# A change to a kernel

A Trainium2 kernel in raw Bass. Each change is traced through the code before it is run; then its result is given, and at the end why.

## The inputs

From the reference program:

~~~python
kernel_name = 'mk_macaron_d1_jaxref_r8_5af665'
~~~

The reference program's inputs, by name, type and shape:

~~~text
L0_attn_x: float32 [4, 512, 128]
L0_attn_Wq: float32 [128, 128]
L0_attn_bq: float32 [128]
L0_attn_Wk: float32 [128, 128]
L0_attn_bk: float32 [128]
L0_attn_Wv: float32 [128, 128]
L0_attn_bv: float32 [128]
L0_attn_Wp: float32 [128, 128]
L0_attn_bp: float32 [128]
L0_attn_Wo: float32 [128, 128]
L0_attn_bo: float32 [128]
L0_attn_u: float32 [1, 16, 1, 8]
L0_attn_v: float32 [1, 16, 1, 8]
L0_ffn_ln1_g: float32 [128]
L0_ffn_ln1_b: float32 [128]
L0_ffn_w1: float32 [512, 128]
L0_ffn_b1: float32 [512]
L0_ffn_ln2_g: float32 [512]
L0_ffn_ln2_b: float32 [512]
L0_ffn_w2: float32 [128, 512]
L0_ffn_b2: float32 [128]
~~~

## The kernel

This version passes the check below. Parts that the changes do not touch are left out, as marked.

~~~python
from contextlib import ExitStack
import numpy as np
import concourse.bass as bass
from concourse import mybir
F32 = mybir.dt.float32
F16 = mybir.dt.float16
U32 = mybir.dt.uint32
ALU = mybir.AluOpType
ACT = mybir.ActivationFunctionType
AX = mybir.AxisListType
B, S, D = 4, 512, 128
H, HP = 16, 8
HID = 512
NT = B * S // 128
HC = HID // 128
NI = 8
NQ = S // 4 // NI
NG = S // NI
KB = S // 32
EPS = 1e-5
SCALE = float(HP) ** -0.5
NP = NQ // 2
ZW = 2 * S - NI
ZB0 = S - NI + 2
STEPS = (27, 22)
TURN_STEPS = ({1: 1, 4: 2, 8: 3}, {0: 1, 3: 2, 6: 3})
XHAT1_STEPS = {12: 0, 16: 1, 19: 2, 22: 3}
TURN1_STEPS = {14: 0, 18: 1, 20: 2, 23: 3}
QK_STEPS = {17: 0, 20: 1, 22: 2, 24: 3}
QK_BANKS = ((0, 1), (0, 1), (4, 5), (0, 1))
VW = S + S // NI
V_GROUPS = 4 * B
V_EARLY = 6
LOADS_EVEN = 10
LOADS_ODD = 8
LOADS_POOL = 13
EARLY = 2 * HP
LOADS = 16
def macaron_kernel(nc, ins, out):
    x_d, w12_d, vectors_d, rows_d, wqkv_d, wo_d, wp_emb_d, ident_d = ins
    qs_dram = nc.dram_tensor("qs_scratch", (D, 2, 3, B * S), F16, kind="Internal").ap()
    qc_dram = nc.dram_tensor("qc_scratch", (H, B, 2, HP, 2, S), F16, kind="Internal").ap()
    kc_dram = nc.dram_tensor("kc_scratch", (H, B, 2, HP, 2, S), F16, kind="Internal").ap()
    z_dram = nc.dram_tensor("z_scratch", (D, 2, 3, 2 * S), F16, kind="Internal").ap()
    at_dram = nc.dram_tensor("attn_scratch", (H, HP, 16, 128), F32, kind="Internal").ap()
    with ExitStack() as ctx:
        def sb(name, shape, dt=F32):
            return ctx.enter_context(nc.sbuf_tensor(name, shape, dt))
        def sem(name):
            return ctx.enter_context(nc.semaphore(name))
# ... lines 51 to 55 left out
        w1T = sb("w1T", [128, HID], F16)
        w2c = sb("w2c", [128, HC, D + 1])
        mean16 = sb("mean16", [128, 1], F16)
        half_const = sb("half_const", [128, D])
        rows = sb("rows", [128, 2, D])
        wo_sb = sb("wo_sb", [128, D])
        vectors = sb("vectors", [128, 20])
        cols = sb("cols", [128, 32])
        minus_half = sb("minus_half", [128, 8])
        stat = sb("stat", [128, 4, 6])
        mv = sb("mv", [128, NT, 2])
        rs = sb("rs", [128, NT])
        gmean = sb("gmean", [128, NT])
# ... lines 69 to 79 left out
        v_diag = sb("v_diag", [128, 2, B * KB, 4, HP])
        sqsum = sb("sqsum", [128, 512])
        o_sb = sb("o_sb", [128, 2, 128])
        pairs = [ctx.enter_context(nc.psum_tensor(f"pair{i}", [128, 2, 512], F32)) for i in range(4)]
        ps = [pairs[i // 2][:, i % 2, :] for i in range(8)]
        pTf = pT[:, :, :, :].rearrange("p a q s -> p (a q s)")
        wq_sb, wk_sb, wv_sb, wp_sb = (pTf[:, 128 * n:128 * n + 128] for n in range(4))
        embT = pTf[:, 512:1024]
        wq_s = pTf[:, 2048:2176]
        w2g = pTf[:, 2176:2688].rearrange("p (c n) -> p c n", c=HC)
        w2b = pTf[:, 2688:3200].rearrange("p (c n) -> p c n", c=HC)
        pf = pTf[:, 3584:4096]
        half = pTf[:, 10240:14336].bitcast(F16).rearrange("p (a n) -> p a n", a=4)
# ... lines 93 to 122 left out
        vectors_in = sem("vectors_in")
        rows_in = sem("rows_in")
        pos_weights_in = sem("pos_weights_in")
        ident_in = sem("ident_in")
        qkv_weights_in = sem("qkv_weights_in")
        wo_in = sem("wo_in")
        step_ready = sem("step_ready")
        half_step_ready = sem("half_step_ready")
        gelu_b1_ready = sem("gelu_b1_ready")
        pivot_summed = sem("pivot_summed")
        pivot_ready = sem("pivot_ready")
        wq_scaled = sem("wq_scaled")
        ones_set = sem("ones_set")
# ... lines 136 to 151 left out
        ff = [{n: sem(f"{n}{f}") for n in ("hid", "gelu", "squared", "sq_summed", "sq_split", "sq_mean",
                                          "gmean", "gmean_sq", "gvar", "gvar_eps", "grstd", "ffn",
                                          "x_const", "x_new")}
              for f in range(2)]
# ... lines 156 to 161 left out
        v_mm = sem("v_mm")
        q_high = sem("q_high")
        q_split = sem("q_split")
        v_extended = sem("v_extended")
        k_high = sem("k_high")
        k_split = sem("k_split")
        k_split_last = sem("k_split_last")
        v_copied = [sem("v_copied_even"), sem("v_copied_odd")]
        bv_mm = sem("bv_mm")
        bo_ready = sem("bo_ready")
        z_out = sem("z_out")
        u_out = [sem(f"u_out{b}") for b in range(B)]
        k_out = sem("k_out")
        q_out = sem("q_out")
# ... lines 176 to 199 left out
        out_done = sem("out_done")
        def x_made(eng, f, t):
            if f == 0:
                eng.wait_ge(x_in[t // 4], 16)
            elif f == 1:
                eng.wait_ge(ff[0]["x_new"], t + 1)
            else:
                eng.wait_ge(x_attn, t // 4 + 1)
        block = ctx.enter_context(nc.Block())
        def sums(m):
            g, c = divmod(m, HC)
            return (HC - 1) * g + max(c, 1)
        def moments(g):
            return pairs[1 + g % 2]
        def out_tile(t):
            return moments(t // 4)[:, t % 4 // 2, t % 2 * (D + 1):(t % 2 + 1) * (D + 1)]
        def v_bank(n):
            return 2 + n % 2 if n < V_EARLY else 2 + (n - V_EARLY) % 4
        def v_groups(step):
            early = [k + 1 for k in QK_STEPS if QK_STEPS[k] < B - 1]
            if step in early:
                return range(2 * early.index(step), 2 * early.index(step) + 2)
            return range(V_EARLY, V_GROUPS) if step - 1 in QK_STEPS else ()
        def score_pair(n):
            return pairs[(0, 1, 3)[n % 3]]
        def slot_before(h, n):
            return h * NP + (n - 2) if n >= 3 else h * NP + ((6, 7, 5)[n] + 1 - NP)
        def v_tiles(n):
            return v_rep[:, 4 * n:4 * n + 4, :].rearrange("p a n -> p (a n)")
        SQ0 = 2 * (D + 1) + 2
        def ln_bank(f, g):
            return 6 + g % 2
        def by_row(n, dst, src):
            if n == 0:
                return (dst.rearrange("p (j i g) -> p j i g", j=4, i=NI),
                        src.rearrange("p (j g i) -> p j i g", j=4, i=NI))
            return dst.rearrange("p (i g) -> p i g", i=NI), src.rearrange("p (g i) -> p i g", i=NI)
        def stage_content(eng, h, par, b, done):
            rows32 = qc_dram.rearrange("h b a p d n -> h b (a p d) n")[h][b]
            dst = stage_c[32 * b:32 * b + 32, par, :].rearrange("r (j b m) -> r j b m", j=4, b=B)[:, :, b]
            eng.dma_start(dst, rows32.rearrange("r (j m) -> r j m", j=4)).then_inc(done, 16)
        def stage_keys(eng, h, par, done):
            eng.dma_start(stage_k[:, par, :], kc_dram.rearrange("h b a p d n -> h (b a p d) n")[h]).then_inc(done, 16)
        def first_keys(eng, b, done):
            c = slice(b * S, (b + 1) * S)
            for a in range(2):
                r = 32 * b + 16 * a
                eng.dma_start(stage_k[r:r + 16, 0, :], rep_ap(half[0:HP, 2 + a, c], [(0, 2), (1, S)]))\
                    .then_inc(done, 16)
        def stage_queries(eng, h, par, done, rows_i=range(NI)):
            q_rows = qs_dram.rearrange("(h p) t k n -> h (p t) k n", p=HP)[h]
            for ii in rows_i:
                i = NI - 1 - ii
                src = q_rows.rearrange("r k (b m) -> r (k b) m", b=B)[:, :, i * NG:(i + 1) * NG]
                dst = stage_q[16 * ii:16 * ii + 16, par, :, :].rearrange(
                    "r k (b m) -> r (k b) m", b=B)[:, :, i * NG:(i + 1) * NG]
                eng.dma_start(dst, src).then_inc(done, 16)
        def write_queries(eng, b, kind, r, done):
            rows = (rep_ap(vl[r, b, :], [(NG, 2), (1, S)]), rep_ap(vh[r, b, :], [(0, 2), (1, S)]),
                    rep_ap(vh[r, b, NG:], [(0, 2), (1, S)]))[kind]
            eng.dma_start(qs_dram[r, :, kind, b * S:(b + 1) * S], rows).then_inc(done, 16)
        def write_content(eng, b, h0, h1, done):
            c = slice(b * S, (b + 1) * S)
            for a in range(2):
                eng.dma_start(qc_dram[h0:h1, b, a].rearrange("h p d n -> h (p d n)"), half[HP * h0:HP * h1, 0:2, c])\
                    .then_inc(done, 16)
        def write_keys(eng, b):
            c = slice(b * S, (b + 1) * S)
            for a in range(2):
                eng.dma_start(kc_dram[:, b, a].rearrange("h p d n -> h (p d n)"),
                              rep_ap(half[:, 2 + a, c], [(0, 2), (1, S)])).then_inc(k_out, 16)
        def rep_ap(view, dims):
            return bass.AP(view.tensor, view.offset, [list(view.ap[0])] + [list(d) for d in dims])
        @block.sync
        def _(sp):
            xv = x_d.rearrange("b (t p) d -> b p t d", p=128)
            for b in range(B):
                sp.dma_start(x[:, 4 * b:4 * b + 4, :], xv[b]).then_inc(x_in[b], 16)
            sp.dma_start(pTf[:, 384:1024], wp_emb_d).then_inc(pos_weights_in, 16)
            sp.dma_start(pTf[:, 0:384], wqkv_d).then_inc(qkv_weights_in, 16)
            sp.dma_start(wo_sb[:, :], wo_d).then_inc(wo_in, 16)
            sp.wait_ge(pos_split, 2)
            for t, kind, src in ((0, 0, 0), (1, 0, 2), (0, 1, 0), (1, 1, 1), (0, 2, 2), (1, 2, 3)):
                sp.dma_start(z_dram[:, t, kind, :], zs[:, src, :]).then_inc(z_out, 16)
            def stage_pos(h, par):
                z_rows = z_dram.rearrange("(h p) t k n -> h (p t) k n", p=HP)[h]
                for kind, lo, hi in ((0, 0, ZW), (1, 0, S), (2, ZB0, ZW)):
                    zr = z_rows[:, kind, :]
                    src = bass.AP(zr.tensor, zr.offset + lo, [[1, NI]] + [list(zr.ap[0])] + [[1, hi - lo]])
                    sp.dma_start(stage_z[:, par, kind, lo:hi], src).then_inc(staged[par], 16)
# ... lines 290 to 328 left out
            def stage(h, par):
                stage_pos(h, par)
                for b in range(B):
                    stage_content(sp, h, par, b, staged[par])
                stage_keys(sp, h, par, staged[par])
                stage_queries(sp, h, par, staged[par])
            sp.wait_ge(scores_ready, NP)
            stage(2, 0)
            def send_o(h, par):
                sp.wait_ge(o_ready, h + 1)
                sp.dma_start(at_dram[h].rearrange("p j n -> j p n"),
                             o_sb[:, par, :]).then_inc(o_out[par], 16)
# ... lines 341 to 348 left out
            def read_o(h):
                sp.dma_start(attnT[HP * h:HP * h + HP, :], at_dram[h]).then_inc(attn_in, 16)
# ... lines 351 to 366 left out
        def _(pool):
# ... lines 368 to 377 left out
            def ln_rstd(f, g, groups=1):
                s = ln[f]
                tiles = slice(4 * g, 4 * (g + groups))
                var, r = mv[:, tiles, 1], rs[:, tiles]
                pool.wait_ge(s["mean"], tiles.stop)
                m, a = (1.0, EPS) if f == 1 else (1 + EPS, EPS * EPS)
                nc.gpsimd.tensor_scalar(r, var, m, a, ALU.mult, ALU.add).then_inc(s["rstd0_"], groups)
                pool.wait_ge(s["rstd0_"], g + groups)
                nc.gpsimd.tensor_tensor(r, r, minus_half[:, 0:4 * groups], ALU.pow).then_inc(s["rstd"], groups)
            def ln_low(f, g):
                s = ln[f]
                c = slice(g * 512, (g + 1) * 512)
                pool.wait_ge(s["xT"], 2 * g + 2)
                nc.gpsimd.tensor_tensor(xT_low[:, c], xT[:, c], xT_high[:, c], ALU.subtract)\
                    .then_inc(s["xT_low"], 1)
            def ffn(f):
                s = ff[f]
                for n in range(STEPS[f]):
                    if n in TURN_STEPS[f] and (f == 0 or n):
                        ln_low(2 * f, TURN_STEPS[f][n])
                    if n in (1, 3) and f == 0:
                        ln_rstd(2 * f, (1, 3).index(n) + 2)
                    g = (n - 2) // 4
                    if n % 4 == 2 and g < B:
                        pool.wait_ge(ln[2 * f]["xhat"], 4 * g + 4)
                        if n == 2 and f == 0:
                            pool.wait_ge(const_ready, 1)
                        part = x[:, 4 * g:4 * g + 4, :]
                        nc.gpsimd.tensor_tensor(part, part, rep_ap(half_const[:, :], [(0, 4), (1, D)]), ALU.add)\
                            .then_inc(s["x_const"], 1)
                    g = (n - 8) // 4
                    if n % 4 == 0 and 0 <= g < B:
                        r, v = grs[:, 4 * g:4 * g + 4], gvar[:, 4 * g:4 * g + 4]
                        pool.wait_ge(s["gvar"], g + 1)
                        nc.gpsimd.tensor_scalar(r, v, 0.0, EPS, ALU.max, ALU.add).then_inc(s["gvar_eps"], 1)
                        pool.wait_ge(s["gvar_eps"], g + 1)
                        nc.gpsimd.tensor_tensor(r, r, minus_half[:, 0:4], ALU.pow).then_inc(s["grstd"], 1)
                    if f == 1:
                        continue
                    if n % 4 == 1 and 0 <= (n - 9) // 4 < B:
                        ln_rstd(1, (n - 9) // 4)
                    if n - 1 in QK_STEPS:
                        b = QK_STEPS[n - 1]
                        pool.wait_ge(q_high, 2 * b + 1)
                        nc.gpsimd.tensor_copy(vh[:, b, S:VW], vh[:, b, 1:NG + 1]).then_inc(v_extended, 1)
                        pool.wait_ge(q_split, 2 * b + 1)
                        nc.gpsimd.tensor_copy(vl[:, b, S:VW], vl[:, b, 1:NG + 1]).then_inc(v_extended, 1)
                        if b < B - 1:
                            c = slice(b * S, (b + 1) * S)
                            pool.wait_ge(k_high, 2 * b + 2)
                            nc.gpsimd.tensor_tensor(kl[:, c], k_full, kh[:, c], ALU.subtract).then_inc(k_split, 1)
                        if b < B - 1:
                            pool.wait_ge(k_split, b + 1)
                            first_keys(pool, b, staged_pool)
                    if n in (22, 24, 26):
                        b = (22, 24, 26).index(n)
                        pool.wait_ge(u_out[b], 32)
                        stage_content(pool, 0, 0, b, staged_pool)
# ... lines 436 to 443 left out
            def spread_v(h, par):
                for quad in range(4):
                    q = slice(32 * quad, 32 * quad + 32)
                    pool.wait_ge(v_diag_ready, h * 4 + quad)
                    nc.gpsimd.tensor_copy(v_diag[q, par, :, quad, :],
                                          v_rep[q, :, bass.ds(h * HP, HP)]).then_inc(v_diag_ready, 1)
            nc.gpsimd.memset(v_diag[:, 1, :, :, :], 0.0).then_inc(v_diag_zero, 1)
            pool.wait_ge(v_diag_zero, 2)
            for par in range(2):
                pool.wait_ge(v_copied[par], V_GROUPS // 2)
            spread_v(0, 0)
            pool.wait_ge(q_out, 16 * 3 * B)
            stage_queries(pool, 1, 1, staged_second)
            spread_v(1, 1)
            pool.wait_ge(v_diag_ready, 8)
            pool.wait_ge(bo_ready, 1)
# ... lines 460 to 483 left out
        def _(act):
# ... lines 485 to 489 left out
            def ln_evac(f, g):
                s = ln[f]
                act.wait_ge(s["turned"], 4 * g + 4)
                c = slice(g * 512, (g + 1) * 512)
                src = ps[ln_bank(f, g)]
                if f == 1:
                    nc.scalar.activation(xT[:, c], src, ACT.Copy).then_inc(s["xT"], 1)
                else:
                    nc.scalar.activation(xT_high[:, c], src, ACT.Identity, scale=g1c, bias=lb1c)\
                        .then_inc(s["xT"], 1)
                    nc.scalar.activation(xT[:, c], src, ACT.Identity, scale=g1c, bias=lb1c)\
                        .then_inc(s["xT"], 1)
            def q_high_halves(b):
                if b == 0:
                    act.wait_ge(bias_cols_ready, 2)
                    act.wait_ge(z_out, 16 * 6)
                act.wait_ge(q_mm, b + 1)
                for n, (hi, bias) in enumerate(((vh[:, b, 0:S], qvc), (uh[:, b * S:(b + 1) * S], quc))):
                    dst, src = by_row(1 - n, hi, ps[QK_BANKS[b][0]])
                    nc.scalar.activation(dst, src, ACT.Identity, bias=bias).then_inc(q_high, 1)
            def k_high_half(b):
                act.wait_ge(k_mm, b + 1)
                nc.scalar.activation(kh[:, b * S:(b + 1) * S], ps[QK_BANKS[b][1]], ACT.Identity, bias=bkc).then_inc(k_high, 1)
                if b < B - 1:
                    if b:
                        act.wait_ge(k_split, b)
                    nc.scalar.activation(k_full, ps[QK_BANKS[b][1]], ACT.Identity, bias=bkc).then_inc(k_high, 1)
            def ffn(f):
                s = ff[f]
                for n in range(STEPS[f]):
                    g, c = divmod(n, HC)
                    if n < NT:
                        act.wait_ge(s["hid"], n + 1)
                        if g >= 2:
                            act.wait_ge(s["ffn"], 4 * (g - 1))
                        nc.scalar.activation(ge[:, n % 8, :], ps[n % 2], ACT.Gelu, scale=wstep[:, 0:1],
                                             bias=b1c[:, c:c + 1]).then_inc(s["gelu"], 1)
                    if n in TURN_STEPS[f]:
                        ln_evac(2 * f, TURN_STEPS[f][n])
                    m = n - 1
                    if 0 <= m < NT:
                        act.wait_ge(s["gelu"], m + 1)
                        if m == 0 and f == 0:
                            act.wait_ge(pivot_ready, 1)
                        if m >= 3:
                            act.wait_ge(s["sq_summed"], sums(m - 3))
                        nc.scalar.activation(sq[:, m % 3, :], ge[:, m % 8, :], ACT.Square,
                                             bias=minus_pivot).then_inc(s["squared"], 1)
                    if f == 1:
                        continue
                    if n == 5:
                        act.wait_ge(pos_mm, 1)
                        nc.scalar.activation(pf, ps[5], ACT.Identity, bias=bpc).then_inc(pos_f, 1)
                    if n in TURN1_STEPS:
                        ln_evac(1, TURN1_STEPS[n])
                    if n - 1 in QK_STEPS:
                        q_high_halves(QK_STEPS[n - 1])
                        k_high_half(QK_STEPS[n - 1])
                        if QK_STEPS[n - 1] == B - 1:
                            act.wait_ge(q_high, 2 * B - 1)
                            write_queries(act, B - 1, 1, slice(0, EARLY), q_first)
                            act.wait_ge(v_extended, 2 * B - 1)
                            write_queries(act, B - 1, 2, slice(0, EARLY), q_first)
                    for m in v_groups(n - 1):
                        if m % 2 == 0:
                            act.wait_ge(v_mm, m + 1)
                            nc.scalar.activation(v_tiles(m), ps[v_bank(m)], ACT.Copy).then_inc(v_copied[0], 1)
            act.wait_ge(vectors_in, 16)
            nc.scalar.activation(gelu_b1, b1c, ACT.Gelu).then_inc(gelu_b1_ready, 1)
            ln_evac(0, 0)
            act.wait_ge(tern_turned, 1)
            nc.scalar.activation(w1T[:, :], ps[0], ACT.Copy).then_inc(w1_ready, 1)
            ffn(0)
            def exp_tile(h, q):
                if q % 2 == 0:
                    act.wait_ge(max_ready, h * NP + (q // 2 + 1))
                    if not (isinstance(h, int) and h * NQ + q < 6):
                        act.wait_ge(pT_ready, slot_before(h, q // 2))
                nc.scalar.activation(probs[:, q % 6, :], score_pair(q // 2)[:, q % 2, :], ACT.Exp,
                                     bias=negmax[:, q % 8:q % 8 + 1],
                                     accum_out=rowsum[:, bass.ds(h * NQ + q, 1)]).then_inc(probs_ready, 1)
            def take_o(h, par, pair):
                act.wait_ge(av_ready, h + 1)
                if not (isinstance(h, int) and h < 2):
                    act.wait_ge(o_out[par], pair * 16)
                nc.scalar.activation(o_sb[:, par, :], ps[4 + par][:, 0:128], ACT.Copy).then_inc(o_ready, 1)
            for h in range(2):
                for q in range(NQ):
                    exp_tile(h, q)
            for h in range(2, 4):
                for q in range(NQ):
                    exp_tile(h, q)
                    if q == 3:
                        take_o(h - 2, h % 2, 0)
            with act.Fori(0, (H - 4) // 2) as it:
# ... lines 585 to 592 left out
            for b in (1, 3):
                for n in range(4):
                    act.wait_ge(rec_turned, n + 1)
                    nc.scalar.activation(
                        rec_tokens[:, b // 2, :].rearrange("p (j q i) -> p q j i", j=4, q=NQ)[:, 4 * n:4 * n + 4],
# ... lines 598 to 602 left out
        def _(dve):
            steps = [0]
            def chain(ins):
                ins.then_inc(dve_step, 1)
                steps[0] += 1
                dve.wait_ge(dve_step, steps[0])
            def ln_stats(f, g):
                s = ln[f]
                for t in range(4 * g, 4 * g + 4):
                    x_made(dve, f, t)
                    if t == 4 * g and (g or f):
                        dve.wait_ge(ln[f if g else f - 1]["mean"], 4 * g if g else NT)
                    nc.vector.bn_stats(stat[:, t % 4, :], x[:, t, :]).then_inc(s["stat"], 1)
                for t in range(4 * g, 4 * g + 4):
                    dve.wait_ge(s["stat"], t + 1)
                    nc.vector.bn_aggr(mv[:, t, :], stat[:, t % 4, :]).then_inc(s["mean"], 1)
            def ln_xhat(f, t):
                s = ln[f]
                dve.wait_ge(s["rstd"], t // 4 + 1)
                if t >= 4:
                    dve.wait_ge(s["turned"], t - 3)
                nc.vector.tensor_scalar(xh[:, t % 4, :], x[:, t, :], mv[:, t, 0:1], rs[:, t:t + 1],
                                        ALU.subtract, ALU.mult).then_inc(s["xhat"], 1)
            def ln_xhats(f, g):
                for t in range(4 * g, 4 * g + 4):
                    ln_xhat(f, t)
            def ternary(n, w):
                sc = wscale[:, n:n + 1]
                nc.vector.tensor_scalar(tmp_t[:, 0, :], w, sc, 0.5, ALU.mult, ALU.is_gt)
                chain(nc.vector.tensor_scalar(tmp_t[:, 1, :], w, sc, -0.5, ALU.mult, ALU.is_lt))
                nc.vector.tensor_tensor(tern[:, n, :], tmp_t[:, 0, :], tmp_t[:, 1, :], ALU.subtract)\
                    .then_inc(tern_ready, 1)
                dve.wait_ge(tern_ready, n + 1)
# ... lines 636 to 665 left out
            def centre_w2():
                dve.wait_ge(w2g_ready, 1)
                dve.wait_ge(w2_summed, 1)
                nc.vector.scalar_tensor_tensor(w2c[:, :, 0:D], rep_ap(ps[4][:, 0:D], [(0, HC), (1, D)]),
                                               -1.0 / HID, w2g, ALU.mult, ALU.add).then_inc(w2_ready, 1)
                dve.wait_ge(rows_in, 16)
                dve.wait_ge(const_summed, 1)
                nc.vector.scalar_tensor_tensor(half_const[:, :], b2_row, 0.5, ps[2][:, 0:D],
                                               ALU.mult, ALU.add).then_inc(const_ready, 1)
            def split_positions():
                dve.wait_ge(pos_f, 1)
                dve.wait_ge(zs_zero, 1)
                chain(nc.vector.tensor_copy(zs[:, 0, 0:S], pf))
                nc.vector.tensor_copy(zs[:, 2, S + 1:2 * S], zs[:, 0, 0:S - 1]).then_inc(pos_split, 1)
                chain(nc.vector.tensor_tensor(zs[:, 1, 0:S], pf, zs[:, 0, 0:S], ALU.subtract))
                nc.vector.tensor_copy(zs[:, 3, S + 1:2 * S], zs[:, 1, 0:S - 1]).then_inc(pos_split, 1)
            def query_biases():
                for dst, src in ((quc, uc), (qvc, vc)):
                    chain(nc.vector.tensor_tensor(dst, bqc, src, ALU.add))
                    nc.vector.tensor_scalar(dst, dst, SCALE, None, ALU.mult).then_inc(bias_cols_ready, 1)
                dve.wait_ge(qkv_weights_in, 16)
                nc.vector.tensor_scalar(wq_s, wq_sb, SCALE, None, ALU.mult).then_inc(wq_scaled, 1)
            def add_attention(b):
                dve.wait_ge(wo_mm, b + 1)
                dve.wait_ge(x_bo, B)
                nc.vector.tensor_tensor(x[:, 4 * b:4 * b + 4, :], x[:, 4 * b:4 * b + 4, :],
                                        ps[4 + b % 2].rearrange("p (t n) -> p t n", t=4), ALU.add)\
                    .then_inc(x_attn, 1)
            def ffn(f):
                s = ff[f]
                for n in range(STEPS[f]):
                    g = (n - 8) // 4
                    if n % 4 == 0 and 0 <= g < B:
                        cols4 = slice(4 * g, 4 * g + 4)
                        dve.wait_ge(s["ffn"], 4 * g + 4)
                        dve.wait_ge(s["sq_mean"], g + 1)
                        mean = moments(g)[:, :, 0:2 * (D + 1)].rearrange("p a (t n) -> p a t n", t=2)[:, :, :, D]
                        nc.vector.tensor_scalar(gmean[:, cols4].rearrange("p (a t) -> p a t", a=2), mean,
                                                minus_pivot, None, ALU.add).then_inc(s["gmean"], 1)
                        dve.wait_ge(s["gmean"], g + 1)
                        nc.vector.tensor_tensor(gmean[:, cols4], gmean[:, cols4], gmean[:, cols4], ALU.mult)\
# ... lines 707 to 721 left out
                        dve.wait_ge(s["sq_summed"], sums(m))
                        if g:
                            dve.wait_ge(s["sq_mean"], g)
                        nc.vector.tensor_copy(sq_high, sqsum[:, :]).then_inc(s["sq_split"], 1)
                        dve.wait_ge(s["sq_split"], 2 * g + 1)
                        nc.vector.tensor_tensor(sq_low, sqsum[:, :], sq_high, ALU.subtract).then_inc(s["sq_split"], 1)
                    g = (n - 9) // 4
                    if n % 4 == 1 and 0 <= g < B:
                        dve.wait_ge(s["grstd"], g + 1)
                        dve.wait_ge(s["x_const"], g + 1)
                        for t in range(4 * g, 4 * g + 4):
                            nc.vector.scalar_tensor_tensor(x[:, t, :], out_tile(t)[:, 0:D], grs[:, t:t + 1],
                                                           x[:, t, :], ALU.mult, ALU.add).then_inc(s["x_new"], 1)
                    if f == 1:
                        continue
                    if n in (3, 5):
                        ln_xhats(0, (n + 1) // 2)
                    if n == 3:
                        ln_stats(0, 3)
                    if n == 6:
                        split_positions()
                    if n == 7:
                        query_biases()
                    if n % 4 == 1 and 0 <= (n - 9) // 4 < B:
                        ln_stats(1, (n - 9) // 4)
                    if n in XHAT1_STEPS:
                        ln_xhats(1, XHAT1_STEPS[n])
                    if n - 1 in QK_STEPS:
                        q_low_halves(QK_STEPS[n - 1])
                        if QK_STEPS[n - 1] == B - 1:
                            k_low_half(B - 1)
                    for m in v_groups(n - 1):
                        if m % 2:
                            dve.wait_ge(v_mm, m + 1)
                            nc.vector.tensor_copy(v_tiles(m), ps[v_bank(m)]).then_inc(v_copied[1], 1)
            def q_low_halves(b):
                c = slice(b * S, (b + 1) * S)
                dve.wait_ge(q_high, 2 * b + 2)
                for n, (hi, lo, bias) in enumerate(((vh[:, b, 0:S], vl[:, b, 0:S], qvc), (uh[:, c], ul[:, c], quc))):
                    dst, src = by_row(1 - n, lo, ps[QK_BANKS[b][0]])
                    high = by_row(1 - n, hi, ps[QK_BANKS[b][0]])[0]
                    for j in range(4 if n else 1):
                        part = (slice(None), j) if n else (slice(None),)
                        ins = nc.vector.scalar_tensor_tensor(dst[part], src[part], bias, high[part],
                                                             ALU.add, ALU.subtract)
                    ins.then_inc(q_split, 1)
            def k_low_half(b):
                c = slice(b * S, (b + 1) * S)
                dve.wait_ge(k_high, 2 * b + 1)
                nc.vector.scalar_tensor_tensor(kl[:, c], ps[QK_BANKS[b][1]], bkc, kh[:, c], ALU.add, ALU.subtract)\
                    .then_inc(k_split_last, 1)
# ... lines 773 to 777 left out
            def row_max(h, n):
                dve.wait_ge(scores_ready, h * NP + (n + 1))
                nc.vector.tensor_reduce(negmax[:, 2 * n % 8:2 * n % 8 + 2], score_pair(n)[:, :, :], AX.X,
                                        ALU.max, negate=True).then_inc(max_ready, 1)
            def turn(h, par, n):
                dve.wait_ge(probs_ready, h * NQ + (2 * n + 2))
                if n == 0 and isinstance(h, int) and h == 1:
                    for b in range(B):
                        dve.wait_ge(u_out[b], 32)
                    dve.wait_ge(k_out, 32 * B)
                    dve.wait_ge(q_out, 16 * 3 * B)
                if n == 0 and not (isinstance(h, int) and h < 2):
                    dve.wait_ge(av_ready, h - 1)
                nc.vector.transpose(pT[:, par, 2 * n:2 * n + 2, :].rearrange("p a s -> p (a s)"),
                                    probs[:, 2 * n % 6:2 * n % 6 + 2, :].rearrange("p a s -> p (a s)"))\
                    .then_inc(pT_ready, 1)
            def head(h, par, first=False):
                for n in range(NP):
                    row_max(h, n)
                    if n >= 1:
                        turn(h, par, n - 1)
                    elif not first:
                        turn(h - 1, 1 - par, NP - 1)
# ... lines 801 to 817 left out
            def scale_attention(b):
                for n in range(4):
                    dve.wait_ge(rec_turned, n + 1)
                    r = ps[n].rearrange("p (q j b i) -> p b q j i", q=4, j=4, b=B)[:, b]
                    a = av[:, b, 4 * n:4 * n + 4]
                    ins = nc.vector.tensor_tensor(a, a, r, ALU.mult)
                ins.then_inc(attn_scaled, 1)
# ... lines 825 to 835 left out
        def _(pe):
# ... lines 837 to 840 left out
            def turn_weights(n, bank):
                pe.wait_ge(tern_ready, n + 1)
                for c in range(HC):
                    ins = nc.tensor.transpose(bank[:, c * 128:(c + 1) * 128],
                                              tern[:, n, c * 128:(c + 1) * 128], ident[:, :])
                ins.then_inc(tern_turned, 1)
            def ln_turn(f, t):
                s = ln[f]
                g = t // 4
                pe.wait_ge(s["xhat"], t + 1)
                if g >= 2:
                    pe.wait_ge(s["xT"], (g - 1) * (1 if f == 1 else 2))
                elif f == 1:
                    pe.wait_ge(ln[0]["xT"], 2 * B)
                nc.tensor.transpose(ps[ln_bank(f, g)][:, (t % 4) * 128:(t % 4 + 1) * 128], xh[:, t % 4, :],
                                    ident[:, :]).then_inc(s["turned"], 1)
            def mean_squares(s, g):
                pe.wait_ge(s["sq_split"], 2 * g + 2)
                for t in range(4):
                    k = slice(t * 128, (t + 1) * 128)
                    o = moments(g)[:, 0, SQ0 + t:SQ0 + t + 1]
                    mm(o, sq_high[:, k], mean16[:, :], start=True, stop=False)
                    ins = mm(o, sq_low[:, k], mean16[:, :], start=False, stop=True)
                ins.then_inc(s["sq_mean"], 1)
# ... lines 865 to 927 left out
            def q_product(b):
                pe.wait_ge(ln[1]["xT"], b + 1)
                if b == 0:
                    pe.wait_ge(wq_scaled, 1)
                    pe.wait_ge(qkv_weights_in, 16)
                    pe.wait_ge(ff[0]["gelu"], NT)
                elif b == 2:
                    pe.wait_ge(ff[0]["x_new"], NT)
                else:
                    pe.wait_ge(q_split, 2 * ((b + 1) // 2))
                mm(ps[QK_BANKS[b][0]], wq_s, xT[:, b * S:(b + 1) * S], start=True, stop=True).then_inc(q_mm, 1)
            def k_product(b):
                if b % 2:
                    pe.wait_ge(k_split, (b + 1) // 2)
                mm(ps[QK_BANKS[b][1]], wk_sb, xT[:, b * S:(b + 1) * S], start=True, stop=True).then_inc(k_mm, 1)
            def v_product(m):
                b, t = divmod(m, 4)
                if m == 0:
                    pe.wait_ge(ff[0]["x_new"], 3 * 4)
                elif m == V_EARLY:
                    pe.wait_ge(ff[0]["x_new"], NT)
                if m in (V_EARLY + 2, V_EARLY + 3):
                    pe.wait_ge(q_split, 2 * 3)
                    pe.wait_ge(k_split, 3)
                elif m >= V_EARLY + 4:
                    pe.wait_ge(v_copied[m % 2], m // 2 - 1)
                elif m >= 2:
                    pe.wait_ge(v_copied[m % 2], m // 2)
                for kq in range(4):
                    tokens = xT[:, b * S + 128 * t + 32 * kq:b * S + 128 * t + 32 * kq + 32]
                    for j in range(4):
                        ins = mm(ps[v_bank(m)][32 * j:32 * j + 32, kq * D:(kq + 1) * D], tokens, wv_sb,
                                 start=True, stop=True, skip_group_check=True)
                ins.then_inc(v_mm, 1)
            pe.wait_ge(ident_in, 16)
            for t in range(4):
# ... lines 964 to 967 left out
            pe.wait_ge(w1_ready, 1)
            ffn(0)
            pe.wait_ge(wo_in, 16)
            pe.wait_ge(vectors_in, 16)
            mm(ps[6][:, 0:D], rep_ap(bvc, [(0, D)]), wo_sb[:, :], start=True, stop=True).then_inc(bv_mm, 1)
            for par in range(2):
                pe.wait_ge(v_copied[par], V_GROUPS // 2)
            pe.wait_ge(bo_ready, 1)
            def scores(h, par, q):
                if not (isinstance(h, int) and h * NQ + q < 6):
                    pe.wait_ge(probs_ready, slot_before(h, q // 2) * 2 + (q % 2 - 1))
                bank = score_pair(q // 2)[:, q % 2, :]
                def rows(a, j):
                    return a.rearrange("k (b g) -> k b g", g=NG)[:, :, j * NQ + q]
                all_rows = stage_c[:, par, :].rearrange("k (m g) -> k m g", g=NQ)[:, :, q]
                for j in range(4):
                    mm(bank[32 * j:32 * j + 32, :], all_rows[:, 32 * j:32 * j + 32], stage_k[:, par, :],
                       start=True, stop=False, skip_group_check=True)
                for j in range(4):
                    a0 = 128 * j + NI * q
                    o = bank[32 * j:32 * j + 32, :]
                    m0 = S - NI - a0
                    mm(o, rows(stage_q[:, par, 0, :], j), stage_z[:, par, 0, m0:m0 + S], start=False,
                       stop=False, skip_group_check=True)
                for j in range(4):
                    a0 = 128 * j + NI * q
                    n = a0 + NI
                    m0 = S - NI - a0
                    mm(bank[32 * j:32 * j + 32, 0:n], rows(stage_q[:, par, 1, :], j),
                       stage_z[:, par, 1, m0:m0 + n], start=False, stop=False, skip_group_check=True)
                for j in range(4):
                    a0 = 128 * j + NI * q
                    m0 = S - NI - a0
                    ins = mm(bank[32 * j:32 * j + 32, a0 + 2:S], rows(stage_q[:, par, 2, :], j),
                             stage_z[:, par, 2, m0 + a0 + 2:m0 + S], start=False, stop=True,
                             skip_group_check=True)
                if q % 2:
                    ins.then_inc(scores_ready, 1)
            def values(h, par, kb, q0=0, q1=NQ):
                if kb == 0:
                    pe.wait_ge(pT_ready, h * NP + q1 // 2)
                    pe.wait_ge(v_diag_ready, (h + 1) * 4)
                    if not (isinstance(h, int) and h < 2):
                        pe.wait_ge(o_ready, h - 1)
                for b in range(B):
                    mov = pT[:, par, q0:q1, 32 * kb + NI * b:32 * kb + NI * (b + 1)]
                    ins = mm(ps[4 + par][32 * b:32 * b + 32, NI * q0:NI * q1],
                             v_diag[:, par, b * KB + kb, :, :].rearrange("p j e -> p (j e)"), mov,
                             start=(kb == 0), stop=(kb == KB - 1), skip_group_check=True)
                if kb == KB - 1 and q1 == NQ:
                    ins.then_inc(av_ready, 1)
            LAG = 6
            def head(h, par, staged_count, first=False):
                pe.wait_ge(staged[par], staged_count)
                for q in range(NQ):
                    scores(h, par, q)
                    if not first and q >= LAG:
                        values(h - 1, 1 - par, q - LAG)
                if not first:
                    for kb in range(NQ - LAG, KB):
                        values(h - 1, 1 - par, kb)
            pe.wait_ge(staged_pool, 16 * LOADS_POOL)
            head(0, 0, 16 * LOADS_EVEN, True)
# ... lines 1031 to 1065 left out
def kernel(**inputs):
# ... lines 1067 to 1090 left out
    for name, value in laid_out:
        value = np.ascontiguousarray(value)
        arrays[f"in_{name}"] = value
        args.append(nc.dram_tensor(f"in_{name}", value.shape, mybir.dt.from_np(value.dtype),
                                   kind="ExternalInput").ap())
    out = nc.dram_tensor("out_0", (B, S, D), F32, kind="ExternalOutput").ap()
# ... lines 1097 to 1100 left out
~~~

## The check

Each version is built for the chip and then run in the instruction-level simulator with its race detector on. The run must end, and the outputs must be finite and agree with the reference within bounds. A version can fail by a data race, a semaphore race, a deadlock, NaN or inf, wrong values, a read of memory that it has not written, or a refusal by the build. The simulator fills memory that was never written with NaN and refuses most reads of bytes that still belong to an earlier tile.

## Change 1, to the kernel above

~~~diff
--- before.py
+++ after.py
@@ -24,13 +24,17 @@
 ZB0 = S - NI + 2
 STEPS = (27, 22)
 TURN_STEPS = ({1: 1, 4: 2, 8: 3}, {0: 1, 3: 2, 6: 3})
-XHAT1_STEPS = {12: 0, 16: 1, 19: 2, 22: 3}
-TURN1_STEPS = {14: 0, 18: 1, 20: 2, 23: 3}
-QK_STEPS = {17: 0, 20: 1, 22: 2, 24: 3}
-QK_BANKS = ((0, 1), (0, 1), (4, 5), (0, 1))
+MOMENT_STEPS = ({8: 0, 12: 1, 16: 2, 18: 3}, {8: 0, 12: 1, 16: 2, 20: 3})
+X_STEPS = ({9: 0, 13: 1, 17: 2, 19: 3}, {9: 0, 13: 1, 17: 2, 21: 3})
+XHAT1_STEPS = {12: 0, 16: 1, 20: 2, 21: 3}
+TURN1_STEPS = {14: 0, 18: 1, 21: 2, 22: 3}
+QK_STEPS = {17: 0, 20: 1, 23: 2, 24: 3}
+QK_BANKS = ((0, 1), (2, 3), (4, 5), (0, 1))
 VW = S + S // NI
 V_GROUPS = 4 * B
-V_EARLY = 6
+V_ACT = 4
+V_HEAD = 12
+V_TILES = {8: 12, 10: 13, 12: 14, 14: 15}
 LOADS_EVEN = 10
 LOADS_ODD = 8
 LOADS_POOL = 13
@@ -59,6 +63,7 @@
         half_const = sb("half_const", [128, D])
         rows = sb("rows", [128, 2, D])
         wo_sb = sb("wo_sb", [128, D])
+        wv = sb("wv", [128, D])
         vectors = sb("vectors", [128, 20])
         cols = sb("cols", [128, 32])
         minus_half = sb("minus_half", [128, 8])
@@ -83,7 +88,8 @@
         pairs = [ctx.enter_context(nc.psum_tensor(f"pair{i}", [128, 2, 512], F32)) for i in range(4)]
         ps = [pairs[i // 2][:, i % 2, :] for i in range(8)]
         pTf = pT[:, :, :, :].rearrange("p a q s -> p (a q s)")
-        wq_sb, wk_sb, wv_sb, wp_sb = (pTf[:, 128 * n:128 * n + 128] for n in range(4))
+        wq_sb, wk_sb, wp_sb = (pTf[:, 128 * n:128 * n + 128] for n in (0, 1, 3))
+        wv_sb = wv[:, :]
         embT = pTf[:, 512:1024]
         wq_s = pTf[:, 2048:2176]
         w2g = pTf[:, 2176:2688].rearrange("p (c n) -> p c n", c=HC)
@@ -126,6 +132,7 @@
         ident_in = sem("ident_in")
         qkv_weights_in = sem("qkv_weights_in")
         wo_in = sem("wo_in")
+        v_weights_in = sem("v_weights_in")
         step_ready = sem("step_ready")
         half_step_ready = sem("half_step_ready")
         gelu_b1_ready = sem("gelu_b1_ready")
@@ -214,12 +221,9 @@
         def out_tile(t):
             return moments(t // 4)[:, t % 4 // 2, t % 2 * (D + 1):(t % 2 + 1) * (D + 1)]
         def v_bank(n):
-            return 2 + n % 2 if n < V_EARLY else 2 + (n - V_EARLY) % 4
+            return 4 + n % 2 if n >= V_HEAD else 2 + n % 4
         def v_groups(step):
-            early = [k + 1 for k in QK_STEPS if QK_STEPS[k] < B - 1]
-            if step in early:
-                return range(2 * early.index(step), 2 * early.index(step) + 2)
-            return range(V_EARLY, V_GROUPS) if step - 1 in QK_STEPS else ()
+            return range(V_HEAD) if QK_STEPS.get(step) == B - 1 else ()
         def score_pair(n):
             return pairs[(0, 1, 3)[n % 3]]
         def slot_before(h, n):
@@ -276,7 +280,8 @@
             for b in range(B):
                 sp.dma_start(x[:, 4 * b:4 * b + 4, :], xv[b]).then_inc(x_in[b], 16)
             sp.dma_start(pTf[:, 384:1024], wp_emb_d).then_inc(pos_weights_in, 16)
-            sp.dma_start(pTf[:, 0:384], wqkv_d).then_inc(qkv_weights_in, 16)
+            sp.dma_start(pTf[:, 0:256], wqkv_d[:, 0:2 * D]).then_inc(qkv_weights_in, 16)
+            sp.dma_start(wv_sb, wqkv_d[:, 2 * D:]).then_inc(v_weights_in, 16)
             sp.dma_start(wo_sb[:, :], wo_d).then_inc(wo_in, 16)
             sp.wait_ge(pos_split, 2)
             for t, kind, src in ((0, 0, 0), (1, 0, 2), (0, 1, 0), (1, 1, 1), (0, 2, 2), (1, 2, 3)):
@@ -405,8 +410,8 @@
                         part = x[:, 4 * g:4 * g + 4, :]
                         nc.gpsimd.tensor_tensor(part, part, rep_ap(half_const[:, :], [(0, 4), (1, D)]), ALU.add)\
                             .then_inc(s["x_const"], 1)
-                    g = (n - 8) // 4
-                    if n % 4 == 0 and 0 <= g < B:
+                    g = MOMENT_STEPS[f].get(n)
+                    if g is not None:
                         r, v = grs[:, 4 * g:4 * g + 4], gvar[:, 4 * g:4 * g + 4]
                         pool.wait_ge(s["gvar"], g + 1)
                         nc.gpsimd.tensor_scalar(r, v, 0.0, EPS, ALU.max, ALU.add).then_inc(s["gvar_eps"], 1)
@@ -414,8 +419,8 @@
                         nc.gpsimd.tensor_tensor(r, r, minus_half[:, 0:4], ALU.pow).then_inc(s["grstd"], 1)
                     if f == 1:
                         continue
-                    if n % 4 == 1 and 0 <= (n - 9) // 4 < B:
-                        ln_rstd(1, (n - 9) // 4)
+                    if n in X_STEPS[f]:
+                        ln_rstd(1, X_STEPS[f][n])
                     if n - 1 in QK_STEPS:
                         b = QK_STEPS[n - 1]
                         pool.wait_ge(q_high, 2 * b + 1)
@@ -514,6 +519,9 @@
                     if b:
                         act.wait_ge(k_split, b)
                     nc.scalar.activation(k_full, ps[QK_BANKS[b][1]], ACT.Identity, bias=bkc).then_inc(k_high, 1)
+            def copy_values(m):
+                act.wait_ge(v_mm, m + 1)
+                nc.scalar.activation(v_tiles(m), ps[v_bank(m)], ACT.Copy).then_inc(v_copied[m % 2], 1)
             def ffn(f):
                 s = ff[f]
                 for n in range(STEPS[f]):
@@ -540,8 +548,6 @@
                     if n == 5:
                         act.wait_ge(pos_mm, 1)
                         nc.scalar.activation(pf, ps[5], ACT.Identity, bias=bpc).then_inc(pos_f, 1)
-                    if n in TURN1_STEPS:
-                        ln_evac(1, TURN1_STEPS[n])
                     if n - 1 in QK_STEPS:
                         q_high_halves(QK_STEPS[n - 1])
                         k_high_half(QK_STEPS[n - 1])
@@ -551,9 +557,10 @@
                             act.wait_ge(v_extended, 2 * B - 1)
                             write_queries(act, B - 1, 2, slice(0, EARLY), q_first)
                     for m in v_groups(n - 1):
-                        if m % 2 == 0:
-                            act.wait_ge(v_mm, m + 1)
-                            nc.scalar.activation(v_tiles(m), ps[v_bank(m)], ACT.Copy).then_inc(v_copied[0], 1)
+                        if m % 2 == 0 or m < V_ACT:
+                            copy_values(m)
+                    if n in TURN1_STEPS:
+                        ln_evac(1, TURN1_STEPS[n])
             act.wait_ge(vectors_in, 16)
             nc.scalar.activation(gelu_b1, b1c, ACT.Gelu).then_inc(gelu_b1_ready, 1)
             ln_evac(0, 0)
@@ -573,9 +580,12 @@
                 if not (isinstance(h, int) and h < 2):
                     act.wait_ge(o_out[par], pair * 16)
                 nc.scalar.activation(o_sb[:, par, :], ps[4 + par][:, 0:128], ACT.Copy).then_inc(o_ready, 1)
-            for h in range(2):
-                for q in range(NQ):
-                    exp_tile(h, q)
+            for q in range(NQ):
+                exp_tile(0, q)
+                if q - 1 in V_TILES:
+                    copy_values(V_TILES[q - 1])
+            for q in range(NQ):
+                exp_tile(1, q)
             for h in range(2, 4):
                 for q in range(NQ):
                     exp_tile(h, q)
@@ -694,8 +704,8 @@
             def ffn(f):
                 s = ff[f]
                 for n in range(STEPS[f]):
-                    g = (n - 8) // 4
-                    if n % 4 == 0 and 0 <= g < B:
+                    g = MOMENT_STEPS[f].get(n)
+                    if g is not None:
                         cols4 = slice(4 * g, 4 * g + 4)
                         dve.wait_ge(s["ffn"], 4 * g + 4)
                         dve.wait_ge(s["sq_mean"], g + 1)
@@ -725,8 +735,8 @@
                         nc.vector.tensor_copy(sq_high, sqsum[:, :]).then_inc(s["sq_split"], 1)
                         dve.wait_ge(s["sq_split"], 2 * g + 1)
                         nc.vector.tensor_tensor(sq_low, sqsum[:, :], sq_high, ALU.subtract).then_inc(s["sq_split"], 1)
-                    g = (n - 9) // 4
-                    if n % 4 == 1 and 0 <= g < B:
+                    g = X_STEPS[f].get(n)
+                    if g is not None:
                         dve.wait_ge(s["grstd"], g + 1)
                         dve.wait_ge(s["x_const"], g + 1)
                         for t in range(4 * g, 4 * g + 4):
@@ -742,8 +752,8 @@
                         split_positions()
                     if n == 7:
                         query_biases()
-                    if n % 4 == 1 and 0 <= (n - 9) // 4 < B:
-                        ln_stats(1, (n - 9) // 4)
+                    if n in X_STEPS[f]:
+                        ln_stats(1, X_STEPS[f][n])
                     if n in XHAT1_STEPS:
                         ln_xhats(1, XHAT1_STEPS[n])
                     if n - 1 in QK_STEPS:
@@ -751,7 +761,7 @@
                         if QK_STEPS[n - 1] == B - 1:
                             k_low_half(B - 1)
                     for m in v_groups(n - 1):
-                        if m % 2:
+                        if m % 2 and m >= V_ACT:
                             dve.wait_ge(v_mm, m + 1)
                             nc.vector.tensor_copy(v_tiles(m), ps[v_bank(m)]).then_inc(v_copied[1], 1)
             def q_low_halves(b):
@@ -931,28 +941,24 @@
                     pe.wait_ge(wq_scaled, 1)
                     pe.wait_ge(qkv_weights_in, 16)
                     pe.wait_ge(ff[0]["gelu"], NT)
-                elif b == 2:
-                    pe.wait_ge(ff[0]["x_new"], NT)
+                elif b < B - 1:
+                    pe.wait_ge(ff[0]["x_new"], 4 * (b + 2))
                 else:
-                    pe.wait_ge(q_split, 2 * ((b + 1) // 2))
+                    pe.wait_ge(q_split, 2)
                 mm(ps[QK_BANKS[b][0]], wq_s, xT[:, b * S:(b + 1) * S], start=True, stop=True).then_inc(q_mm, 1)
             def k_product(b):
-                if b % 2:
-                    pe.wait_ge(k_split, (b + 1) // 2)
+                if b == B - 1:
+                    pe.wait_ge(k_split, 1)
                 mm(ps[QK_BANKS[b][1]], wk_sb, xT[:, b * S:(b + 1) * S], start=True, stop=True).then_inc(k_mm, 1)
             def v_product(m):
                 b, t = divmod(m, 4)
                 if m == 0:
-                    pe.wait_ge(ff[0]["x_new"], 3 * 4)
-                elif m == V_EARLY:
-                    pe.wait_ge(ff[0]["x_new"], NT)
-                if m in (V_EARLY + 2, V_EARLY + 3):
-                    pe.wait_ge(q_split, 2 * 3)
-                    pe.wait_ge(k_split, 3)
-                elif m >= V_EARLY + 4:
-                    pe.wait_ge(v_copied[m % 2], m // 2 - 1)
-                elif m >= 2:
-                    pe.wait_ge(v_copied[m % 2], m // 2)
+                    pe.wait_ge(v_weights_in, 16)
+                if m in (0, 2):
+                    pe.wait_ge(q_split, m + 4)
+                    pe.wait_ge(k_split, m // 2 + 2)
+                elif m >= 4:
+                    pe.wait_ge(v_copied[m % 2], m // 2 if m >= V_HEAD else m // 2 - 1)
                 for kq in range(4):
                     tokens = xT[:, b * S + 128 * t + 32 * kq:b * S + 128 * t + 32 * kq + 32]
                     for j in range(4):
@@ -971,7 +977,7 @@
             pe.wait_ge(vectors_in, 16)
             mm(ps[6][:, 0:D], rep_ap(bvc, [(0, D)]), wo_sb[:, :], start=True, stop=True).then_inc(bv_mm, 1)
             for par in range(2):
-                pe.wait_ge(v_copied[par], V_GROUPS // 2)
+                pe.wait_ge(v_copied[par], V_HEAD // 2)
             pe.wait_ge(bo_ready, 1)
             def scores(h, par, q):
                 if not (isinstance(h, int) and h * NQ + q < 6):
@@ -1021,6 +1027,8 @@
                 pe.wait_ge(staged[par], staged_count)
                 for q in range(NQ):
                     scores(h, par, q)
+                    if first and q in V_TILES:
+                        v_product(V_TILES[q])
                     if not first and q >= LAG:
                         values(h - 1, 1 - par, q - LAG)
                 if not first:
~~~

### Trace

1. Hunks in order.
   - Constants: `MOMENT_STEPS`, `X_STEPS`; XHAT1/TURN1/QK steps moved; QK banks for b=1 become (2,3); `V_ACT=4`, `V_HEAD=12`, `V_TILES`.
   - New tile `wv` (512 B per partition); `wv_sb` moves off `pTf[:, 256:384]`; new semaphore `v_weights_in`; the qkv load is split in two.
   - `v_bank` and `v_groups` rewritten: 12 tiles after step 24, tiles 12..15 in banks 4,5 later.
   - Pool: moments and `ln_rstd(1, g)` follow the new tables.
   - ACT: `copy_values(m)` increments `v_copied[m % 2]`; it takes even m and m<4; `ln_evac(1, ..)` moves later in an iteration; head 0 copies tiles 12..15.
   - DVE: tables; copies only odd m≥4.
   - PE: new waits in `q_product`, `k_product`, `v_product`; `V_HEAD // 2` before scores; late `v_product` in head 0.

2. Weights. Who writes `wv` before its first read? `sp.dma_start(wv_sb, wqkv_d[:, 2 * D:]).then_inc(v_weights_in, 16)`, and `v_product(0)` waits for 16. `wq_sb` and `wk_sb` come from `pTf[:, 0:256]` under `qkv_weights_in`, which `q_product(0)` awaits. One DMA per semaphore, full count 16: this closes.

3. QK banks. Can b=1 in banks 2,3 meet FFN moments there? `moments(g)` is banks 2,3 for g=0,2 and 4,5 for g=1,3. `q_product(1)` waits `x_new` ≥ 12, the last DVE read of group 2. `q_product(2)` waits 16 for banks 4,5, which covers group 3. For b=3 the banks are 0,1: `q_split` ≥ 2 means DVE finished b=0's low halves, which themselves wait `q_high` 2; `k_split` ≥ 1 comes from Pool after `k_high` ≥ 2, both ACT reads of bank 1. All reads are covered.

4. Steps against each other. DVE gives group 2 `x_new` at step 17 and group 3 at step 19; PE asks at 20 and 23. DVE xhat of group 2 at step 20, PE turn at 21, ACT evacuation at 21; xhat of group 3 at DVE step 21 waits `turned` 9..12, which PE gives at its step 21 after the b=1 products of step 20. PE's b=1 products need xT group 1, evacuated by ACT at step 18. No printed cycle. The moments of group 3 at step 18 need `sq_mean` 4; the DVE sum steps and PE `mean_squares` steps stand in lines left out, so whether step 18 is late enough is not decided here.

5. V banks on first use. `v_bank(n)` is 2 + n%4 for n<12: m=0→2, 1→3, 2→4, 3→5, 4→2, 5→3, 6→4, 7→5. m=0 waits `q_split` 4 and `k_split` 2, releasing banks 2,3 from b=1; m=2 waits 6 and 3, releasing 4,5 from b=2. m=1 and m=3 follow in PE order behind those waits. First uses close.

6. V banks on reuse, even side. m=4 waits `v_copied[0]` ≥ 1 (tile 0), m=6 waits ≥ 2 (tiles 0,2), m=8 ≥ 3, m=10 ≥ 4. Only ACT increments `v_copied[0]`, through tiles 0,2,4,6,8,10, in FIFO order. Each count names one set of tiles.

7. V banks on reuse, odd side. m=5 waits ≥ 1, m=7 waits ≥ 2 (intended tiles 1,3), m=9 ≥ 3, m=11 ≥ 4. Who increments `v_copied[1]`? Tiles 1 and 3 come from ACT (`m % 2 == 0 or m < V_ACT`), tiles 5,7,9,11 from DVE (`m % 2 and m >= V_ACT`). In the old code DVE alone did it during this phase. Question: is ACT's copy of tile 3 ordered before DVE's copy of tile 5?
   - DVE's tile 5 waits only `v_mm` ≥ 6, given by `v_product(5)`.
   - `v_product(5)` waits `v_copied[1]` ≥ 1, met by tile 1. The PE products before it need `v_copied[0]` ≥ 1 (tile 0).
   - DVE's earlier work at n=25, `q_low_halves(3)` and `k_low_half(3)`, waits on `q_high` and `k_high`, which ACT issues before any V copy.
   Nothing makes DVE tile 5 wait for ACT tile 3, nor the reverse.

8. Consequence at m=7. The count 2 can be tiles {1,3} or {1,5}. Does PE's own order help? `v_product(6)` comes first and needs `v_copied[0]` ≥ 2, so tile 2 is done on ACT. Tile 3 is ACT's next instruction after tile 2, and no wait covers its completion. With {1,5}, `v_product(7)` may write bank 5 while ACT still reads tile 3 from bank 5. The PSUM page of the Trainium skill makes a TensorE write beside a ScalarE read of one bank and quadrant a collision. The wait is therefore ambiguous, with a possible bank conflict behind it. m=9 waiting 3 is equally loose: tile 5 is needed, and {1,3,5} is the only set reaching 3 once DVE's tile 7 requires `v_product(7)`; should m=7 have slipped, {1,5,7} also reaches 3.

9. Late tiles. `v_product(12)` in bank 4 waits `v_copied[0]` ≥ 6, all of 0..10; m=13 waits `v_copied[1]` ≥ 6, all of 1..11; m=14 and 15 wait 7. Scores use pairs 0,1,3, so banks 4,5 are free of them. ACT copies 12 after `exp_tile(0, 9)`; PE issues tile 12 after score 8 and needs that copy only at q=12. `values(0, ..)` in bank 4 waits `v_diag_ready` 4, and Pool's `spread_v` waits `v_copied` 8 on both parities. This closes, and no cycle shows. Where `xT` lies is left out, so its life into head 0 is not judged.

10. Weighing. The certain flaw by construction is the wait `v_copied[1]` ≥ 2 for tile 7: increments from two engines, unordered, can meet it. A detector of semaphore races would name the wait or the unordered increments whatever the actual timing; the bank 5 conflict is the data-race face of the same fault and depends more on how it is reported. A step-18 deadlock remains possible only through unseen lines. The forecast is a semaphore race, on `v_copied[1]`.

Verdict before the run: it fails with a semaphore race (chance of passing: 10 in 100).

### Result

The version failed with a semaphore race.

~~~text
SemaphoreRace: PE (I-2895) waits for semaphore $199 v_copied_odd >= 2, which can be met by Activation (I-892) (incremented it to 2) and also by DVE (I-1901) (incremented it to 3): on hardware the wait may pass after either.
~~~

## Trying a fix

Step 7 found this: the Activation increment to 2 is tile 3, the DVE increment to 3 is tile 5, and the PE wait for 2 on `v_copied_odd` is tile 7's. A repair must order DVE's first odd copy after ACT's tile 3; a wait before tile 5 does so.

~~~diff
--- before.py
+++ after.py
@@ -763,4 +763,6 @@
                     for m in v_groups(n - 1):
                         if m % 2 and m >= V_ACT:
+                            if m == V_ACT + 1:
+                                dve.wait_ge(v_copied[1], V_ACT // 2)
                             dve.wait_ge(v_mm, m + 1)
                             nc.vector.tensor_copy(v_tiles(m), ps[v_bank(m)]).then_inc(v_copied[1], 1)
~~~

Before tile 5 only tiles 1 and 3 can raise the count to 2, so every later DVE increment follows them, and the counts for tiles 7, 9 and 11 become exact. ACT reaches tile 3 without needing tile 5, so no cycle is added. Tiles 13 and 15 follow PE waits for 6 and 7. The remaining risk is a hidden fault around `xT` during head 0, whose placement is not printed. Chance of passing: 77 in 100.

The patched version passed the check.

The run confirms that holding DVE's tile 5 until `v_copied[1]` reaches 2 removes the race; no `xT` fault showed, and the patched version was not run on a chip. The patch cures the fault. It gives up the overlap of DVE's tile 5 with ACT's tiles 2 and 3; tile 1 was already ordered before it, since `v_product(5)` waits for `v_copied[1]` ≥ 1. Another place is PE: `v_product(5)` could wait for 2 instead of 1, since tile 5 needs its `v_mm`. The "must" before the run is too strict: with a semaphore of their own for ACT's tiles 1 and 3, and the PE and Pool waits counted to match, tile 5 would need no order after tile 3. Neither of these two repairs was run.

## Why change 1 failed

An increment that a wait did not count is safe when it is ordered after the wait, or after the increments that the wait counted; tile 5's was neither. In the first passing kernel only DVE incremented `v_copied[1]`.

On a chip, {1,5} would let PE write bank 5 while ACT reads it, a collision by the Trainium skill's PSUM page. Tile 3 directly follows tile 2 on ACT, and `v_product(6)` runs after tile 2, so whether they overlap is not run.

The trace in hindsight. The forecast was right, and by the real cause. Step 7 decided it by finding two engines behind `v_copied[1]`; step 8 put it at `v_product(7)` with count 2.

Step 8 is false where it says "m=9 waiting 3 is equally loose". Tile 9 reuses bank 3, whose reader is tile 5, and ACT supplies only tiles 1 and 3 by then, so every count of 3 includes tile 5. `v_product(8)` before it also needs tile 4 copied, which follows tile 3 on ACT, so tile 3 is in too.

Step 4 rested on left-out PE lines for the order of turns and products. Its doubt about step 18 is answered, for the simulator, by the patched version, which passed with that schedule unchanged. The bank 5 conflict was not reported.

To carry over. When copies are redistributed between engines, list for each semaphore every engine that still increments it. For each wait, check whether its count can be reached by more than one set of increments.
